# A change to a kernel

A Trainium2 kernel in raw Bass. Each change is traced through the code before it is run; then its result is given, and at the end why.

## The inputs

From the reference program:

~~~python
kernel_name = 'mk_xattn_ffn_d1_seqx_r8_2f834d'
~~~

The reference program's inputs, by name, type and shape:

~~~text
x: float32 [32, 128, 128]
ctx_1024: float32 [32, 128, 128]
L0_xattn_wq_w: float32 [16, 128, 8]
L0_xattn_wq_b: float32 [16, 8]
L0_xattn_wk_w: float32 [16, 128, 8]
L0_xattn_wk_b: float32 [16, 8]
L0_xattn_wv_w: float32 [16, 128, 8]
L0_xattn_wv_b: float32 [16, 8]
L0_xattn_wo_w: float32 [128, 128]
L0_xattn_wo_b: float32 [128]
L0_ffn_norm_w: float32 [128]
L0_ffn_w1: float32 [512, 128]
L0_ffn_w3: float32 [512, 128]
L0_ffn_w2: float32 [128, 512]
L0_ffn_gate_w: float32 [8, 128]
L0_ffn_a1: float32 [8, 16, 128]
L0_ffn_b1: float32 [8, 512, 16]
L0_ffn_a3: float32 [8, 16, 128]
L0_ffn_b3: float32 [8, 512, 16]
L0_ffn_a2: float32 [8, 16, 512]
L0_ffn_b2: float32 [8, 128, 16]
~~~

## The kernel

This version passes the check below. Parts that the changes do not touch are left out, as marked.

~~~python
from contextlib import ExitStack
import concourse.bass as bass
from concourse import mybir
F32 = mybir.dt.float32
F32R = mybir.dt.float32r
BF16 = mybir.dt.bfloat16
U32 = mybir.dt.uint32
ALU = mybir.AluOpType
ACT = mybir.ActivationFunctionType
AX_X = mybir.AxisListType.X
BATCH, SEQ, D = 32, 128, 128
HEADS, DK = 16, 8
FF, EXPERTS, RANK, TOP = 512, 8, 16, 2
ER = EXPERTS * RANK
P = 128
TILES = 4
BLK = TILES * SEQ
BLOCKS = BATCH // TILES
CHUNKS = FF // P
LN_EPS, RMS_EPS = 1e-5, 1e-6
LORA_SCALE = 32.0 / 16.0
STEPS = [(0, 0), (1, 0), (0, 1), (1, 1), (2, 0), (3, 0), (2, 1), (3, 1)]
NSTEPS = len(STEPS)
SECOND = [STEPS.index((c, 1)) for c in range(CHUNKS)]
SILU_RING = 4
AHEAD = 2
TERMS = ((0, 0), (0, 1), (1, 0))
class Signal:
    def __init__(self, sem, per_block):
        self.sem, self.per_block = sem, per_block
    def of(self, block, n=None):
        return block * self.per_block + (self.per_block if n is None else n)
def build_program(nc: bass.Bass, x, ctx_t, wq, wq_b, wkv, wkv_b, wo_t, wo_b, norm_w, gate_t, w1_t, w3_t,
                  w2_t, a1_t, a3_t, a2_t, b1, b3, b2, head_mask, identity, expert_iota, out):
    with ExitStack() as ctx:
        def sb(name, shape, dt=F32):
            return ctx.enter_context(nc.sbuf_tensor(name, shape, dt))
        def psum(name):
            return ctx.enter_context(nc.psum_tensor(name, [P, BLK], F32))
        def sem(name):
            return ctx.enter_context(nc.semaphore(name))
        def signal(name, per_block=1):
            return Signal(sem(name), per_block)
# ... lines 44 to 54 left out
        ident = sb("ident", [P, P])
# ... lines 56 to 71 left out
        w2a2 = [sb("w2a2_hi", [P, CHUNKS, D + ER], F32R), sb("w2a2_lo", [P, CHUNKS, D + ER], F32R)]
        b2_raw = sb("b2_raw", [P, D])
        b2_split = [sb("b2_hi", [P, D], F32R), sb("b2_lo", [P, D], F32R)]
# ... lines 75 to 94 left out
        x1 = [sb(f"x1_{i}", [P, TILES, D]) for i in range(3)]
# ... lines 96 to 110 left out
        w_first = [sb(f"w_first{i}", [P, TILES]) for i in range(2)]
# ... lines 112 to 114 left out
        masks = [sb(f"masks{i}", [P, TOP, BLK]) for i in range(2)]
# ... lines 116 to 118 left out
        act_first = sb("act_first", [P, CHUNKS, BLK])
        act_second = sb("act_second", [P, CHUNKS, BLK])
        scaled = sb("scaled", [P, 2, BLK])
        b_split = [sb("b_hi", [P, CHUNKS, BLK], F32R), sb("b_lo", [P, CHUNKS, BLK], F32R)]
        z_split = [sb("z_hi", [P, CHUNKS, BLK], F32R), sb("z_lo", [P, CHUNKS, BLK], F32R)]
        v_parts = sb("v_parts", [P, 2, BLK])
        v = sb("v", [P, BLK])
        v_split = [sb("v_hi", [P, BLK], F32R), sb("v_lo", [P, BLK], F32R)]
        o_t = sb("o_t", [P, BLK])
        y = sb("y", [P, TILES, D])
        h1_ps = [psum("h1_ps0"), psum("h1_ps1")]
        h3_ps = [psum("h3_ps0"), psum("h3_ps1")]
        z_ps, b_ps = psum("z_ps"), psum("b_ps")
        even_ps, odd_ps = psum("even_ps"), psum("odd_ps")
        def xn_t_bank(n):
            return h1_ps[0] if n < AHEAD else z_ps
        def kv_bank(n, half):
            return h3_ps[half] if n < AHEAD else (b_ps, z_ps)[half]
        def q_bank(n):
            return h1_ps[1] if n < AHEAD else odd_ps
        ktv_bank, o_bank = z_ps, b_ps
        heads_bank = wo_bank = logits_bank = y_bank = even_ps
        tok_bank = out_bank = odd_ps
        mask_bank, ratio_bank, u_bank = h1_ps, h1_ps[0], h3_ps
        ident_in = sem("ident_in")
        qkv_w_in = sem("qkv_w_in")
        attn_w_in = sem("attn_w_in")
        lora_w_in = sem("lora_w_in")
        hidden_w_in = sem("hidden_w_in")
        down_w_in = sem("down_w_in")
        const_pool = sem("const_pool")
        ident_bf_ready = sem("ident_bf_ready")
        wo_ready = sem("wo_ready")
        nw_ready = sem("nw_ready")
        gate_w_ready = sem("gate_w_ready")
        w_hi_ready = sem("w_hi_ready")
        w_lo_ready = sem("w_lo_ready")
        x_loaded = [signal("x_loaded0", 16), signal("x_loaded1", 16)]
        ctx_loaded = signal("ctx_loaded", 16)
        stats_done = signal("stats_done")
        mv_done = signal("mv_done")
        var_done = signal("var_done")
        rstd_done = signal("rstd_done")
        shift_done = signal("shift_done")
        xn_done = signal("xn_done")
# ... lines 164 to 200 left out
        w_first_done = signal("w_first_done")
# ... lines 202 to 216 left out
        silu_done = signal("silu_done", NSTEPS)
        act_done = signal("act_done", NSTEPS)
        mask_scaled = signal("mask_scaled")
        scaled_done = signal("scaled_done", CHUNKS - 1)
        scaled_last = signal("scaled_last")
        total_pair = signal("total_pair")
        total_done = signal("total_done", 2)
        b_hi_done = signal("b_hi_done", CHUNKS - 1)
        b_lo_pair = signal("b_lo_pair")
        b_lo_done = signal("b_lo_done", 2)
        z_hi_done = signal("z_hi_done", CHUNKS - 1)
        z_lo_pair = signal("z_lo_pair")
        z_lo_done = signal("z_lo_done", 2)
        a2z_mm = signal("a2z_mm")
        a2b_mm = signal("a2b_mm")
        v_part_done = signal("v_part_done", 2)
        v_done = signal("v_done")
        v_hi_done = signal("v_hi_done")
        v_lo_done = signal("v_lo_done")
        o_t_mm = signal("o_t_mm")
        o_t_done = signal("o_t_done")
        y_mm = signal("y_mm")
        y_done = signal("y_done")
        stored = signal("stored", 16)
        def tile4(ap):
            return ap[:].rearrange("p (t d) -> p t d", t=TILES)
        def flat(ap):
            return ap[:].rearrange("p t d -> p (t d)")
        def as_f32(ap):
            return ap.bitcast(F32)
        PARTS = (slice(0, 2), slice(2, 3), slice(3, 4))
        QKV_W_IN, ATTN_W_IN, LORA_W_IN, HIDDEN_W_IN, DOWN_W_IN = 4 * 16, 3 * 16, 5 * 16, 4 * 16, 3 * 16
        block = ctx.enter_context(nc.Block())
        @block.sync
        def _(sp):
            def load_x(n):
                if n >= 2:
                    sp.wait_ge(x1_done.sem, x1_done.of(n - 2))
                sp.dma_start(flat(x_in[n % 2]), x[:, n * BLK:(n + 1) * BLK]).then_inc(x_loaded[n % 2].sem, 16)
            def load_ctx(n):
                if n - 1 < AHEAD:
                    sp.wait_ge(kv_mm.sem, kv_mm.of(n - 1))
                else:
                    sp.wait_ge(ctx_lo_done.sem, ctx_lo_done.of(n - 1 - AHEAD))
                sp.dma_start(ctx_in[:], ctx_t[:, n * BLK:(n + 1) * BLK]).then_inc(ctx_loaded.sem, 16)
            def store(n):
                sp.wait_ge(y_done.sem, y_done.of(n))
                sp.dma_start(out[:, n * BLK:(n + 1) * BLK], flat(y)).then_inc(stored.sem, 16)
            load_x(0)
            sp.dma_start(wkv_sb[:], wkv).then_inc(qkv_w_in, 16)
            sp.dma_start(ident[:], identity).then_inc(ident_in, 16)
            sp.dma_start(wq_sb[:], wq).then_inc(qkv_w_in, 16)
            sp.dma_start(mask_sb[:], head_mask).then_inc(attn_w_in, 16)
            sp.dma_start(wo_raw[:], wo_t).then_inc(attn_w_in, 16)
            load_x(1)
            sp.dma_start(w13_raw[:, 0, :], w1_t).then_inc(hidden_w_in, 16)
            sp.dma_start(w13_raw[:, 1, :], w3_t).then_inc(hidden_w_in, 16)
            load_ctx(1)
            sp.dma_start(w2a2_raw[:, :, 0:D], w2_t.rearrange("(c p) d -> p c d", p=P)).then_inc(down_w_in, 16)
            sp.dma_start(w2a2_raw[:, :, D:D + ER], a2_t.rearrange("(c p) e -> p c e", p=P)).then_inc(down_w_in, 16)
            sp.dma_start(b2_raw[:], b2).then_inc(down_w_in, 16)
            load_x(2)
            load_ctx(2)
            for b in range(BLOCKS):
                if b + 3 < BLOCKS:
                    load_x(b + 3)
                    load_ctx(b + 3)
                if b > 0:
                    store(b - 1)
            store(BLOCKS - 1)
            sp.wait_ge(stored.sem, stored.of(BLOCKS - 1))
        @block.tensor
        def _(pe):
            def turn(dst, src):
                for t in range(TILES):
                    mm = nc.tensor.transpose(dst[:, t * P:(t + 1) * P], src(t), ident[:])
                return mm
            def by_tile(dst, stationary, moving, n=P):
                for t in range(TILES):
                    mm = nc.tensor.matmul(dst[:, t * n:(t + 1) * n], stationary(t), moving(t), start=True, stop=True)
                return mm
            def turn_x(n):
                if n >= AHEAD + 1:
                    pe.wait_ge(v_part_done.sem, v_part_done.of(n - 3, 1))
                elif n == 1:
                    pe.wait_ge(xn_t_done.sem, xn_t_done.of(0))
                pe.wait_ge(xn_done.sem, xn_done.of(n))
                turn(xn_t_bank(n), lambda t: xn[:, t, :]).then_inc(xn_t_mm.sem, 1)
            def keys_values_ahead(n, half):
                if n > 0:
                    pe.wait_ge(kv_done.sem, kv_done.of(n - 1, half + 1))
                pe.wait_ge(ctx_loaded.sem, ctx_loaded.of(n))
                for j in range(2):
                    t = 2 * half + j
                    mm = nc.tensor.matmul(kv_bank(n, half)[:, j * 2 * P:(j + 1) * 2 * P],
                                          ctx_in[:, t * SEQ:(t + 1) * SEQ], wkv_sb[:], start=True, stop=True)
                mm.then_inc(kv_mm.sem, 1)
            def keys_values(n, half):
                if half == 0:
                    pe.wait_ge(ctx_hi_done.sem, ctx_hi_done.of(n - AHEAD))
                    pe.wait_ge(ctx_lo_done.sem, ctx_lo_done.of(n - AHEAD))
                    if n >= AHEAD + 1:
                        pe.wait_ge(v_part_done.sem, v_part_done.of(n - 3))
                else:
                    pe.wait_ge(xn_t_done.sem, xn_t_done.of(n))
                for j in range(2):
                    t = 2 * half + j
                    for i, (w, m) in enumerate(TERMS):
                        mm = nc.tensor.matmul(kv_bank(n, half)[:, j * 2 * P:(j + 1) * 2 * P],
                                              ctx_split[m][:, t * SEQ:(t + 1) * SEQ], wkv_split[w][:],
                                              start=(i == 0), stop=(i == 2))
                mm.then_inc(kv_mm.sem, 1)
            def queries(n):
                if n >= AHEAD + 1:
                    pe.wait_ge(o_t_done.sem, o_t_done.of(n - 3))
                elif n == AHEAD:
                    pe.wait_ge(t_lo_done.sem, t_lo_done.of(0))
                elif n == 1:
                    pe.wait_ge(q_t_done.sem, q_t_done.of(0))
                pe.wait_ge(xn_t_done.sem, xn_t_done.of(n))
                nc.tensor.matmul(q_bank(n)[:], wq_sb[:], xn_t[:], start=True, stop=True).then_inc(q_mm.sem, 1)
            def keys_times_values(n):
                pe.wait_ge(kv_done.sem, kv_done.of(n))
                if n == 1:
                    pe.wait_ge(ktv_done.sem, ktv_done.of(0))
                by_tile(ktv_bank, lambda t: kv[:, t, 0:P], lambda t: kv[:, t, P:2 * P]).then_inc(ktv_mm.sem, 1)
            def attention_out(n):
                pe.wait_ge(q_t_done.sem, q_t_done.of(n))
                pe.wait_ge(ktv_done.sem, ktv_done.of(n))
                if n == 1:
                    pe.wait_ge(o_shifted.sem, o_shifted.of(0))
                by_tile(o_bank, lambda t: q_t[:, t * P:(t + 1) * P], lambda t: ktv[:, t, :]).then_inc(o_mm.sem, 1)
            def turn_heads(n):
                pe.wait_ge(heads_done.sem, heads_done.of(n))
                if n > 0:
                    pe.wait_ge(logits_done.sem, logits_done.of(n - 1))
                turn(heads_bank, lambda t: heads[:, t, :]).then_inc(heads_t_mm.sem, 1)
            def project(n):
                pe.wait_ge(heads_t_done.sem, heads_t_done.of(n))
                by_tile(wo_bank, lambda t: heads_t[:, t * P:(t + 1) * P], lambda t: wo_sb[:]).then_inc(wo_mm.sem, 1)
            def turn_tok(n):
                if n + 1 < BLOCKS:
                    if n >= 1:
                        pe.wait_ge(q_t_done.sem, q_t_done.of(n + 1))
                else:
                    pe.wait_ge(o_t_done.sem, o_t_done.of(n - 2))
                pe.wait_ge(tok_done.sem, tok_done.of(n))
                turn(tok_bank, lambda t: tok[:, t, :]).then_inc(tok_t_mm.sem, 1)
            def gate(n):
                if n >= 2:
                    pe.wait_ge(y_done.sem, y_done.of(n - 2))
                else:
                    pe.wait_ge(x1_done.sem, x1_done.of(n))
                pe.wait_ge(tok_t_done.sem, tok_t_done.of(n))
                by_tile(logits_bank, lambda t: tok_t[:, t * P:(t + 1) * P], lambda t: gate_sb[:], EXPERTS)\
                    .then_inc(logits_mm.sem, 1)
            def spread_masks(n):
                for k in range(TOP):
                    if n == 0:
                        pe.wait_ge((xn_t_done, q_t_done)[k].sem, (xn_t_done, q_t_done)[k].of(1))
                    else:
                        pe.wait_ge(silu_done.sem, silu_done.of(n - 1, 7 + k))
                    pe.wait_ge(spread_done.sem, spread_done.of(n, k + 1))
                    by_tile(mask_bank[k], lambda t: spread[:, k, t].rearrange("p e r -> p (e r)"),
                            lambda t: ident_bf[:]).then_inc(masks_mm.sem, 1)
            def turn_ratio(n):
                pe.wait_ge(masks_done.sem, masks_done.of(n, 1))
                pe.wait_ge(e_gap_done.sem, e_gap_done.of(n))
                turn(ratio_bank, lambda t: e_gap[:, t:t + 1].to_broadcast([P, P])).then_inc(ratio_mm.sem, 1)
            def lora_in(n, s):
                if n == 0:
                    pe.wait_ge(kv_done.sem, kv_done.of(1, s + 1))
                else:
                    pe.wait_ge(act_done.sem, act_done.of(n - 1, 7 + s))
                if s == 0:
                    pe.wait_ge(t_hi_done.sem, t_hi_done.of(n))
                    pe.wait_ge(t_lo_done.sem, t_lo_done.of(n))
                for i, (w, m) in enumerate(TERMS):
                    mm = nc.tensor.matmul(u_bank[s][:], a13[w][:, s, :], t_split[n % 2][m][:], start=(i == 0),
                                          stop=(i == 2))
                mm.then_inc(u_mm.sem, 1)
            def hidden(b, n, halves=(0, 1)):
                c, k = STEPS[n]
                cols = slice(c * P, (c + 1) * P)
                for s in halves:
# ... lines 402 to 420 left out
                    for i, (w, m) in enumerate(((0, 0), (1, 0), (0, 1))):
                        if s == 0 and n == 0 and m == 1:
                            pe.wait_ge(um_first_lo.sem, um_first_lo.of(b))
                        mm = nc.tensor.matmul(banks[n % 2][:], b13[w][:, s, cols], um[k][m][:, s, :], start=False,
                                              stop=(i == 2), skip_group_check=True)
                    mm.then_inc(done.sem, 1)
            def a2_product(b, c, k):
                if c == 0:
# ... lines 429 to 432 left out
                    else:
                        pe.wait_ge(v_part_done.sem, v_part_done.of(b - 1))
                bank, split, lo_pair, lo_done, done = ((z_ps, z_split, z_lo_pair, z_lo_done, a2z_mm),
                                                       (b_ps, b_split, b_lo_pair, b_lo_done, a2b_mm))[k]
                if c < 2:
                    pe.wait_ge(lo_pair.sem, lo_pair.of(b))
                else:
                    pe.wait_ge(lo_done.sem, lo_done.of(b, c - 1))
                for i, (w, m) in enumerate(TERMS):
                    mm = nc.tensor.matmul(bank[:], w2a2[w][:, c, D:D + ER], split[m][:, c, :],
                                          start=(c == 0 and i == 0), stop=(c == CHUNKS - 1 and i == 2),
                                          skip_group_check=True)
                if c == CHUNKS - 1:
                    mm.then_inc(done.sem, 1)
            def w2_product(b, c):
                if c == 0:
                    if b + 1 < BLOCKS:
                        pe.wait_ge(t_hi_done.sem, t_hi_done.of(b + 1))
                        pe.wait_ge(t_lo_done.sem, t_lo_done.of(b + 1))
                    else:
                        pe.wait_ge(o_t_done.sem, o_t_done.of(b - 1))
                for i, (w, m) in enumerate(TERMS):
                    nc.tensor.matmul(out_bank[:], w2a2[w][:, c, 0:D], z_split[m][:, c, :], start=(c == 0 and i == 0),
                                     stop=False, skip_group_check=True)
            def b2_product(b):
                pe.wait_ge(v_hi_done.sem, v_hi_done.of(b))
                pe.wait_ge(v_lo_done.sem, v_lo_done.of(b))
                for i, (w, m) in enumerate(TERMS):
                    mm = nc.tensor.matmul(out_bank[:], b2_split[w][:], v_split[m][:], start=False, stop=(i == 2),
                                          skip_group_check=True)
                mm.then_inc(o_t_mm.sem, 1)
            def tail(b):
                pe.wait_ge(o_t_done.sem, o_t_done.of(b))
                if b + 2 < BLOCKS:
                    pe.wait_ge(x1_done.sem, x1_done.of(b + 2))
                elif b + 1 < BLOCKS:
                    pe.wait_ge(logits_done.sem, logits_done.of(b + 1))
                else:
                    pe.wait_ge(y_done.sem, y_done.of(b - 1))
                turn(y_bank, lambda t: o_t[:, t * P:(t + 1) * P]).then_inc(y_mm.sem, 1)
            pe.wait_ge(qkv_w_in, QKV_W_IN)
            keys_values_ahead(0, 0)
            pe.wait_ge(ident_in, 16)
            turn_x(0)
            keys_values_ahead(0, 1)
# ... lines 478 to 499 left out
            for b in range(BLOCKS):
# ... lines 501 to 535 left out
                a2_product(b, 0, 1)
                a2_product(b, 0, 0)
                a2_product(b, 1, 1)
                a2_product(b, 1, 0)
                if late:
                    spread_masks(b + 1)
                w2_product(b, 0)
                w2_product(b, 1)
                if late:
                    lora_in(b + 1, 0)
                    lora_in(b + 1, 1)
                a2_product(b, 2, 1)
                a2_product(b, 2, 0)
                if late:
                    w2_product(b, 2)
                    turn_ratio(b + 1)
                a2_product(b, 3, 1)
                a2_product(b, 3, 0)
                if not late:
                    w2_product(b, 2)
                w2_product(b, 3)
            b2_product(BLOCKS - 1)
            tail(BLOCKS - 1)
        @block.scalar
        def _(sc):
            def normalise(dst, src, scale, bias, done):
                for t in range(TILES):
                    op = nc.scalar.activation(dst[:, t, :], src[:, t, :], ACT.Identity, bias=bias[:, t:t + 1],
                                              scale=scale[:, t:t + 1])
                op.then_inc(done.sem, 1)
            def normal_x(n):
                sc.wait_ge(shift_done.sem, shift_done.of(n))
                normalise(xn, x_in[n % 2], rstd, shift, xn_done)
            def x_turned(n):
                sc.wait_ge(xn_t_mm.sem, xn_t_mm.of(n))
                nc.scalar.copy(xn_t[:], xn_t_bank(n)[:]).then_inc(xn_t_done.sem, 1)
            def ctx_high(n):
                sc.wait_ge(ctx_loaded.sem, ctx_loaded.of(n))
                sc.wait_ge(kv_mm.sem, kv_mm.of(n - 1))
                nc.scalar.copy(ctx_split[0][:], ctx_in[:]).then_inc(ctx_hi_done.sem, 1)
            def queries(n):
                sc.wait_ge(q_mm.sem, q_mm.of(n))
                nc.scalar.activation(q_t[:], q_bank(n)[:], ACT.Identity, bias=bq_sb[:, 0:1]).then_inc(q_t_done.sem, 1)
            def exp_o(n):
                sc.wait_ge(o_shifted.sem, o_shifted.of(n))
                nc.scalar.activation(e_o[:], e_o[:], ACT.Exp).then_inc(o_exp.sem, 1)
            def heads_turned(n):
                sc.wait_ge(heads_t_mm.sem, heads_t_mm.of(n))
                nc.scalar.copy(heads_t[:], heads_bank[:]).then_inc(heads_t_done.sem, 1)
            def normal_tok(n):
                sc.wait_ge(shift2_done.sem, shift2_done.of(n))
                normalise(tok, x1[n % 3], rstd2, shift2, tok_done)
            def tok_turned(n):
                sc.wait_ge(tok_t_mm.sem, tok_t_mm.of(n))
                nc.scalar.copy(t_split[n % 2][0][:], tok_bank[:]).then_inc(t_hi_done.sem, 1)
                nc.scalar.copy(tok_t[:], tok_bank[:]).then_inc(tok_t_done.sem, 1)
            def exp_gap(n):
                sc.wait_ge(gap_done.sem, gap_done.of(n))
                nc.scalar.activation(e_gap[:], gap[:], ACT.Exp).then_inc(e_gap_done.sem, 1)
            def spread_onehot(n, k):
                done = (onehot_done, onehot_diff)[k]
                sc.wait_ge(done.sem, done.of(n))
                src = onehot[:, 2 * k].unsqueeze(3).to_broadcast([P, TILES, EXPERTS, RANK])
                nc.scalar.copy(spread[:, k], src).then_inc(spread_done.sem, 1)
            def mask(n, k):
                sc.wait_ge(masks_mm.sem, masks_mm.of(n, k + 1))
                if n >= 2:
                    sc.wait_ge(v_part_done.sem, v_part_done.of(n - 2, k + 1))
                nc.scalar.copy(masks[n % 2][:, k, :], mask_bank[k][:]).then_inc(masks_done.sem, 1)
            def ratio_turned(n):
                sc.wait_ge(ratio_mm.sem, ratio_mm.of(n))
                if n >= 1:
                    sc.wait_ge(scaled_done.sem, scaled_done.of(n - 1))
                    sc.wait_ge(scaled_last.sem, scaled_last.of(n - 1))
                nc.scalar.copy(ratio[:], ratio_bank[:]).then_inc(ratio_done.sem, 1)
            def um_high(n, k):
                sc.wait_ge(umf_done.sem, umf_done.of(n, 2 * k + 2))
                nc.scalar.copy(um[k][0][:], umf[k][:]).then_inc(um_hi_done.sem, 1)
            def silu_step(b, n):
                sc.wait_ge(h1_mm.sem, h1_mm.of(b, n + 1))
                nc.scalar.activation(silu[:, n % SILU_RING, :], h1_ps[n % 2][:], ACT.Silu).then_inc(silu_done.sem, 1)
            def b_high(b, part):
                sc.wait_ge(act_done.sem, act_done.of(b, SECOND[part + 1] + 1))
                nc.scalar.copy(b_split[0][:, PARTS[part], :], act_second[:, PARTS[part], :]).then_inc(b_hi_done.sem, 1)
            def z_high(b, part):
                if part == 0:
                    sc.wait_ge(total_pair.sem, total_pair.of(b))
                else:
                    sc.wait_ge(total_done.sem, total_done.of(b, part))
                nc.scalar.copy(z_split[0][:, PARTS[part], :], act_first[:, PARTS[part], :]).then_inc(z_hi_done.sem, 1)
            def v_high(b):
                sc.wait_ge(v_done.sem, v_done.of(b))
                nc.scalar.copy(v_split[0][:], v[:]).then_inc(v_hi_done.sem, 1)
            def output_t(b):
                sc.wait_ge(o_t_mm.sem, o_t_mm.of(b))
                nc.scalar.copy(o_t[:], out_bank[:]).then_inc(o_t_done.sem, 1)
            sc.dma_start(ctx_in[:], ctx_t[:, 0:BLK]).then_inc(ctx_loaded.sem, 16)
            sc.dma_start(bkv_sb[:], wkv_b.partition_broadcast(P)).then_inc(qkv_w_in, 16)
            sc.dma_start(bq_sb[:], wq_b).then_inc(qkv_w_in, 16)
# ... lines 635 to 657 left out
            sc.wait_ge(down_w_in, DOWN_W_IN)
            nc.scalar.copy(w2a2[0][:], w2a2_raw[:]).then_inc(w_hi_ready, 1)
            spread_onehot(0, 0)
            spread_onehot(0, 1)
            exp_gap(0)
            nc.scalar.activation(b2_split[0][:], b2_raw[:], ACT.Identity, scale=LORA_SCALE).then_inc(w_hi_ready, 1)
            mask(0, 0)
            mask(0, 1)
            nc.scalar.copy(wkv_split[0][:], wkv_sb[:]).then_inc(w_hi_ready, 1)
            um_high(0, 0)
            ratio_turned(0)
            um_high(0, 1)
            ctx_high(2)
            for b in range(BLOCKS):
# ... lines 672 to 695 left out
                silu_step(b, 5)
                if b + 3 < BLOCKS:
                    ctx_high(b + 3)
                silu_step(b, 6)
                silu_step(b, 7)
                b_high(b, 1)
                if late:
                    spread_onehot(b + 1, 0)
                    spread_onehot(b + 1, 1)
                b_high(b, 2)
                z_high(b, 1)
                z_high(b, 2)
                if late:
                    mask(b + 1, 0)
                    mask(b + 1, 1)
                    exp_gap(b + 1)
                if early:
                    exp_o(b + 2)
                if late:
                    um_high(b + 1, 0)
                    ratio_turned(b + 1)
                    um_high(b + 1, 1)
            v_high(BLOCKS - 1)
            output_t(BLOCKS - 1)
        @block.vector
        def _(ve):
            def moments(src, st, mean_var, st_sig, mv_sig, n):
                for t in range(TILES):
                    op = nc.vector.bn_stats(st[:, t, :], src[:, t, :])
                op.then_inc(st_sig.sem, 1)
                ve.wait_ge(st_sig.sem, st_sig.of(n))
                nc.vector.memset(carrier[:], 0.0)
                for t in range(TILES):
                    op = nc.vector.bn_aggr(mean_var[:, t, :], st[:, t, :])
                op.then_inc(mv_sig.sem, 1)
            def normalise(dst, src, mean_var, rs, rstd_sig, n, done):
                ve.wait_ge(rstd_sig.sem, rstd_sig.of(n))
                for t in range(TILES):
                    op = nc.vector.tensor_scalar(dst[:, t, :], src[:, t, :], mean_var[:, t, 0:1], rs[:, t:t + 1],
                                                 ALU.subtract, ALU.mult)
                op.then_inc(done.sem, 1)
            def moments_x(n):
                ve.wait_ge(x_loaded[n % 2].sem, x_loaded[n % 2].of(n // 2))
                if n > 0:
                    ve.wait_ge(shift_done.sem, shift_done.of(n - 1))
                moments(x_in[n % 2], stats, mv, stats_done, mv_done, n)
            def keys_values(n, half):
                ve.wait_ge(kv_mm.sem, kv_mm.of(n, half + 1))
                nc.vector.tensor_tensor(kv[:, 2 * half:2 * half + 2, :],
                                        kv_bank(n, half)[:].rearrange("p (t d) -> p t d", t=2),
                                        bkv_sb[:].unsqueeze(1).to_broadcast([P, 2, 2 * P]), ALU.add)\
                    .then_inc(kv_done.sem, 1)
            def mask_ktv(n):
                ve.wait_ge(ktv_mm.sem, ktv_mm.of(n))
                nc.vector.tensor_tensor(ktv[:], tile4(ktv_bank), mask_sb[:].unsqueeze(1).to_broadcast([P, TILES, P]),
                                        ALU.mult).then_inc(ktv_done.sem, 1)
            def shift_o(n):
                ve.wait_ge(o_mm.sem, o_mm.of(n))
                o = o_bank[:].rearrange("p (g k) -> p g k", k=DK)
                nc.vector.tensor_reduce(top_o[:], o, AX_X, ALU.max).then_inc(top_o_done.sem, 1)
                ve.wait_ge(top_o_done.sem, top_o_done.of(n))
                if n > 0:
                    ve.wait_ge(heads_done.sem, heads_done.of(n - 1))
                nc.vector.tensor_tensor(e_o[:], o, top_o[:].unsqueeze(2).to_broadcast([P, TILES * HEADS, DK]),
                                        ALU.subtract).then_inc(o_shifted.sem, 1)
            def sum_exp(n):
                ve.wait_ge(o_exp.sem, o_exp.of(n))
                nc.vector.tensor_reduce(sum_o[:], e_o[:], AX_X, ALU.add).then_inc(sum_o_done.sem, 1)
                ve.wait_ge(sum_o_done.sem, sum_o_done.of(n))
                nc.vector.reciprocal(rec_o[:], sum_o[:]).then_inc(rec_o_done.sem, 1)
            def residual(n):
                ve.wait_ge(wo_mm.sem, wo_mm.of(n))
                nc.vector.tensor_tensor(x1[n % 3][:], tile4(wo_bank), x_in[n % 2][:], ALU.add).then_inc(x1_done.sem, 1)
            def moments_x1(n):
                ve.wait_ge(x1_done.sem, x1_done.of(n))
                moments(x1[n % 3], stats2, mv2, stats2_done, mv2_done, n)
            def tok_low(n):
                ve.wait_ge(t_hi_done.sem, t_hi_done.of(n))
                ve.wait_ge(tok_t_done.sem, tok_t_done.of(n))
                nc.vector.tensor_tensor(t_split[n % 2][1][:], tok_bank[:], as_f32(t_split[n % 2][0][:]), ALU.subtract)\
                    .then_inc(t_lo_done.sem, 1)
            def top_logits(n):
                ve.wait_ge(logits_mm.sem, logits_mm.of(n))
                nc.vector.tensor_copy(flat(logits), logits_bank[:, 0:TILES * EXPERTS]).then_inc(logits_done.sem, 1)
                ve.wait_ge(logits_done.sem, logits_done.of(n))
                nc.vector.memset(carrier[:], 0.0)
                for t in range(TILES):
                    op = nc.vector.max(top_l[:, t, :], logits[:, t, :])
                op.then_inc(top_l_done.sem, 1)
                ve.wait_ge(top_l_done.sem, top_l_done.of(n))
                nc.vector.tensor_tensor(gap[:], top_l[:, :, 1], top_l[:, :, 0], ALU.subtract).then_inc(gap_done.sem, 1)
            def onehots(n):
                for t in range(TILES):
                    op = nc.vector.max_index(top_i[:, t, :], top_l[:, t, :], logits[:, t, :])
                op.then_inc(top_i_done.sem, 1)
                ve.wait_ge(top_i_done.sem, top_i_done.of(n))
                for k in range(TOP):
                    op = nc.vector.tensor_tensor(onehot[:, k], iota_sb[:].unsqueeze(1).to_broadcast([P, TILES, EXPERTS]),
                                                 top_i[:, :, k:k + 1].to_broadcast([P, TILES, EXPERTS]), ALU.is_equal)
                op.then_inc(onehot_done.sem, 1)
                ve.wait_ge(onehot_done.sem, onehot_done.of(n))
                nc.vector.tensor_tensor(onehot[:, 2], onehot[:, 1], onehot[:, 0], ALU.subtract)\
                    .then_inc(onehot_diff.sem, 1)
            def first_weight(n):
                ve.wait_ge(e_gap_done.sem, e_gap_done.of(n))
                nc.vector.tensor_scalar(den[:], e_gap[:], 1.0, None, ALU.add).then_inc(den_done.sem, 1)
                ve.wait_ge(den_done.sem, den_done.of(n))
                nc.vector.reciprocal(w_first[n % 2][:], den[:]).then_inc(w_first_done.sem, 1)
            def mask_u(n, k):
                if n > 0 and k == 1:
                    ve.wait_ge(um_diff_lo.sem, um_diff_lo.of(n - 1))
                ve.wait_ge(masks_done.sem, masks_done.of(n, k + 1))
                for s in range(2):
                    ve.wait_ge(u_mm.sem, u_mm.of(n, s + 1))
                    nc.vector.tensor_tensor(umf[k][:, s, :], u_bank[s][:], masks[n % 2][:, k, :], ALU.mult)\
                        .then_inc(umf_done.sem, 1)
            def um_low(n):
                ve.wait_ge(um_hi_done.sem, um_hi_done.of(n, 1))
                nc.vector.tensor_tensor(um[0][1][:], umf[0][:], as_f32(um[0][0][:]), ALU.subtract)\
                    .then_inc(um_first_lo.sem, 1)
            def act_step(b, n):
                c, k = STEPS[n]
                if b > 0 and k == 0 and c < 2:
                    ve.wait_ge(z_lo_pair.sem, z_lo_pair.of(b - 1))
                if b > 0 and k == 1 and c < 2:
                    ve.wait_ge(b_lo_pair.sem, b_lo_pair.of(b - 1))
                if b > 0 and k == 1 and c == 2:
                    ve.wait_ge(scaled_done.sem, scaled_done.of(b - 1))
                ve.wait_ge(silu_done.sem, silu_done.of(b, n + 1))
                ve.wait_ge(h3_mm.sem, h3_mm.of(b, n + 1))
                nc.vector.tensor_tensor((act_first, act_second)[k][:, c, :], silu[:, n % SILU_RING, :],
                                        h3_ps[n % 2][:], ALU.mult).then_inc(act_done.sem, 1)
            def scale_last(b):
                ve.wait_ge(total_pair.sem, total_pair.of(b))
                ve.wait_ge(act_done.sem, act_done.of(b))
                nc.vector.tensor_tensor(scaled[:, 1, :], act_second[:, 3, :], ratio[:], ALU.mult)\
                    .then_inc(scaled_last.sem, 1)
            def total(b, c):
                if c == 2:
                    ve.wait_ge(scaled_done.sem, scaled_done.of(b))
                else:
                    ve.wait_ge(scaled_last.sem, scaled_last.of(b))
                nc.vector.tensor_tensor(act_first[:, c, :], act_first[:, c, :], scaled[:, c - 2, :], ALU.add)\
                    .then_inc(total_done.sem, 1)
            def b_low(b, part):
                ve.wait_ge(b_hi_done.sem, b_hi_done.of(b, part + 1))
                nc.vector.tensor_tensor(b_split[1][:, PARTS[part], :], act_second[:, PARTS[part], :],
                                        as_f32(b_split[0][:, PARTS[part], :]), ALU.subtract).then_inc(b_lo_done.sem, 1)
            def z_low(b, part):
                ve.wait_ge(z_hi_done.sem, z_hi_done.of(b, part + 1))
                nc.vector.tensor_tensor(z_split[1][:, PARTS[part], :], act_first[:, PARTS[part], :],
                                        as_f32(z_split[0][:, PARTS[part], :]), ALU.subtract).then_inc(z_lo_done.sem, 1)
            def v_part(b, k):
                done = (a2z_mm, a2b_mm)[k]
                ve.wait_ge(done.sem, done.of(b))
                if k == 1:
                    ve.wait_ge(mask_scaled.sem, mask_scaled.of(b))
                elif b > 0:
                    ve.wait_ge(v_done.sem, v_done.of(b - 1))
                nc.vector.tensor_tensor(v_parts[:, k, :], (z_ps, b_ps)[k][:], masks[b % 2][:, k, :], ALU.mult)\
                    .then_inc(v_part_done.sem, 1)
            def v_sum(b):
                ve.wait_ge(v_part_done.sem, v_part_done.of(b))
                nc.vector.tensor_tensor(v[:], v_parts[:, 0, :], v_parts[:, 1, :], ALU.add).then_inc(v_done.sem, 1)
            def v_low(b):
                ve.wait_ge(v_hi_done.sem, v_hi_done.of(b))
                nc.vector.tensor_tensor(v_split[1][:], v[:], as_f32(v_split[0][:]), ALU.subtract)\
                    .then_inc(v_lo_done.sem, 1)
            def finish(b):
                ve.wait_ge(y_mm.sem, y_mm.of(b))
                ve.wait_ge(w_first_done.sem, w_first_done.of(b))
                if b > 0:
                    ve.wait_ge(stored.sem, stored.of(b - 1))
                for t in range(TILES):
                    op = nc.vector.scalar_tensor_tensor(out=y[:, t, :], in0=y_bank[:, t * P:(t + 1) * P],
                                                        scalar=w_first[b % 2][:, t:t + 1], in1=x1[b % 3][:, t, :],
                                                        op0=ALU.mult, op1=ALU.add)
                op.then_inc(y_done.sem, 1)
            def low(i, split, raw, scale):
                ve.wait_ge(w_hi_ready, i + 1)
                if scale is None:
                    op = nc.vector.tensor_tensor(split[1][:], raw[:], as_f32(split[0][:]), ALU.subtract)
                else:
                    op = nc.vector.scalar_tensor_tensor(out=split[1][:], in0=raw[:], scalar=scale,
                                                        in1=as_f32(split[0][:]), op0=ALU.mult, op1=ALU.subtract)
                op.then_inc(w_lo_ready, 1)
            moments_x(0)
            ve.wait_ge(ident_in, 16)
            nc.vector.tensor_copy(ident_bf[:], ident[:]).then_inc(ident_bf_ready, 1)
            normalise(xn, x_in[0], mv, rstd, rstd_done, 0, xn_done)
            ve.wait_ge(qkv_w_in, QKV_W_IN)
# ... lines 887 to 891 left out
            nc.vector.scalar_tensor_tensor(out=wo_sb[:], in0=bo_sb[:], scalar=1.0 / HEADS, in1=wo_raw[:],
                                           op0=ALU.mult, op1=ALU.add).then_inc(wo_ready, 1)
            ve.wait_ge(xn_t_mm.sem, xn_t_mm.of(0))
            normalise(xn, x_in[1], mv, rstd, rstd_done, 1, xn_done)
            shift_o(0)
            ve.wait_ge(lora_w_in, LORA_W_IN)
            nc.vector.tensor_scalar(nw_sb[:], nw_raw[:], (1.0 + RMS_EPS) ** -0.5, None, ALU.mult).then_inc(nw_ready, 1)
            sum_exp(0)
            keys_values(1, 0)
            keys_values(1, 1)
            ve.wait_ge(nw_ready, 1)
            nc.vector.tensor_scalar(gate_sb[:], gate_raw[:], nw_sb[:, 0:1], None, ALU.mult).then_inc(gate_w_ready, 1)
            residual(0)
            moments_x1(0)
# ... lines 906 to 923 left out
            for b in range(BLOCKS):
# ... lines 925 to 948 left out
                if early:
                    shift_o(b + 2)
                if late:
                    onehots(b + 1)
                act_step(b, 6)
                act_step(b, 7)
                scale_last(b)
                total(b, 2)
                total(b, 3)
                b_low(b, 1)
                b_low(b, 2)
                z_low(b, 1)
                z_low(b, 2)
                if late:
                    mask_u(b + 1, 0)
                if early:
                    sum_exp(b + 2)
                if late:
                    um_low(b + 1)
                    mask_u(b + 1, 1)
                    first_weight(b + 1)
                v_part(b, 0)
                v_part(b, 1)
            v_sum(BLOCKS - 1)
            v_low(BLOCKS - 1)
            finish(BLOCKS - 1)
        @block.gpsimd
        def _(pool):
            def inverse_root(mean_var, var_out, neg, rs, sh, var_sig, rstd_sig, shift_sig, n, eps):
                nc.gpsimd.tensor_tensor(neg[:], mean_var[:, :, 0], minus_one[:], ALU.mult)
                nc.gpsimd.tensor_tensor(var_out[:], mean_var[:, :, 1], eps[:], ALU.add).then_inc(var_sig.sem, 1)
                pool.wait_ge(var_sig.sem, var_sig.of(n))
                nc.gpsimd.tensor_tensor(rs[:], var_out[:], minus_half[:], ALU.pow).then_inc(rstd_sig.sem, 1)
                pool.wait_ge(rstd_sig.sem, rstd_sig.of(n))
                nc.gpsimd.tensor_tensor(sh[:], neg[:], rs[:], ALU.mult).then_inc(shift_sig.sem, 1)
            def rstd_x(n):
                pool.wait_ge(mv_done.sem, mv_done.of(n))
                if n > 0:
                    pool.wait_ge(xn_done.sem, xn_done.of(n - 1))
                inverse_root(mv, var_eps, neg_mean, rstd, shift, var_done, rstd_done, shift_done, n, eps_ln)
            def rstd_x1(n):
                pool.wait_ge(mv2_done.sem, mv2_done.of(n))
                if n > 0:
                    pool.wait_ge(tok_done.sem, tok_done.of(n - 1))
                inverse_root(mv2, var_eps2, neg_mean2, rstd2, shift2, var2_done, rstd2_done, shift2_done, n, eps_rms)
            def ctx_low(n):
                pool.wait_ge(ctx_hi_done.sem, ctx_hi_done.of(n - AHEAD))
                nc.gpsimd.tensor_tensor(ctx_split[1][:], ctx_in[:], as_f32(ctx_split[0][:]), ALU.subtract)\
                    .then_inc(ctx_lo_done.sem, 1)
            def norm_heads(n):
                pool.wait_ge(rec_o_done.sem, rec_o_done.of(n))
                nc.gpsimd.tensor_tensor(heads[:].rearrange("p t (h k) -> p (t h) k", k=DK), e_o[:],
                                        rec_o[:].unsqueeze(2).to_broadcast([P, TILES * HEADS, DK]), ALU.mult)\
                    .then_inc(heads_done.sem, 1)
            def um_low(n):
                pool.wait_ge(um_hi_done.sem, um_hi_done.of(n))
                nc.gpsimd.tensor_tensor(um[1][1][:], umf[1][:], as_f32(um[1][0][:]), ALU.subtract)\
                    .then_inc(um_diff_lo.sem, 1)
            def scale_mask(b):
                pool.wait_ge(umf_done.sem, umf_done.of(b))
                pool.wait_ge(ratio_done.sem, ratio_done.of(b))
                nc.gpsimd.tensor_tensor(masks[b % 2][:, 1, :], masks[b % 2][:, 1, :], ratio[:], ALU.mult)\
                    .then_inc(mask_scaled.sem, 1)
            def v_sum(b):
                pool.wait_ge(v_part_done.sem, v_part_done.of(b))
                nc.gpsimd.tensor_tensor(v[:], v_parts[:, 0, :], v_parts[:, 1, :], ALU.add).then_inc(v_done.sem, 1)
            def v_low(b):
                pool.wait_ge(v_hi_done.sem, v_hi_done.of(b))
                nc.gpsimd.tensor_tensor(v_split[1][:], v[:], as_f32(v_split[0][:]), ALU.subtract)\
                    .then_inc(v_lo_done.sem, 1)
            def scale_step(b, c):
                if c == 0 and b > 0:
                    pool.wait_ge(total_done.sem, total_done.of(b - 1))
                pool.wait_ge(act_done.sem, act_done.of(b, SECOND[c] + 1))
                nc.gpsimd.tensor_tensor(scaled[:, c % 2, :], act_second[:, c, :], ratio[:], ALU.mult)\
                    .then_inc(scaled_done.sem, 1)
            def total_first(b):
                pool.wait_ge(scaled_done.sem, scaled_done.of(b, 2))
                nc.gpsimd.tensor_tensor(act_first[:, 0:2, :], act_first[:, 0:2, :], scaled[:], ALU.add)\
                    .then_inc(total_pair.sem, 1)
            def b_low(b):
                pool.wait_ge(b_hi_done.sem, b_hi_done.of(b, 1))
                nc.gpsimd.tensor_tensor(b_split[1][:, PARTS[0], :], act_second[:, PARTS[0], :],
                                        as_f32(b_split[0][:, PARTS[0], :]), ALU.subtract).then_inc(b_lo_pair.sem, 1)
            def z_low(b):
                pool.wait_ge(z_hi_done.sem, z_hi_done.of(b, 1))
                nc.gpsimd.tensor_tensor(z_split[1][:, PARTS[0], :], act_first[:, PARTS[0], :],
                                        as_f32(z_split[0][:, PARTS[0], :]), ALU.subtract).then_inc(z_lo_pair.sem, 1)
            nc.gpsimd.memset(eps_ln[:], LN_EPS)
            nc.gpsimd.memset(eps_rms[:], LN_EPS * RMS_EPS / (1.0 + RMS_EPS))
# ... lines 1039 to 1070 left out
_OUT = "out_dram"
def kernel(**inputs):
# ... lines 1073 to 1077 left out
    def heads_side_by_side(w):
        return w.transpose(1, 0, 2).reshape(D, HEADS * DK)
# ... lines 1080 to 1101 left out
    for name, value in arrays.items():
        value = np.ascontiguousarray(value)
        feed[f"in_{name}_dram"] = value
        args.append(nc.dram_tensor(f"in_{name}_dram", value.shape, mybir.dt.from_np(value.dtype), kind="ExternalInput").ap())
    args.append(nc.dram_tensor(_OUT, (SEQ, BATCH * D), F32, kind="ExternalOutput").ap())
# ... lines 1107 to 1110 left out
~~~

## The check

Each version is built for the chip and then run in the instruction-level simulator with its race detector on. The run must end, and the outputs must be finite and agree with the reference within bounds. A version can fail by a data race, a semaphore race, a deadlock, NaN or inf, wrong values, a read of memory that it has not written, or a refusal by the build. The simulator fills memory that was never written with NaN and refuses most reads of bytes that still belong to an earlier tile.

## Change 1, to the kernel above

~~~diff
--- before.py
+++ after.py
@@ -238,6 +238,15 @@
         y_mm = signal("y_mm")
         y_done = signal("y_done")
         stored = signal("stored", 16)
+        last_v_part = sem("last_v_part")
+        last_v = sem("last_v")
+        last_v_hi = sem("last_v_hi")
+        last_v_lo = sem("last_v_lo")
+        last_o_t_mm = sem("last_o_t_mm")
+        last_o_t = sem("last_o_t")
+        last_y_mm = sem("last_y_mm")
+        last_y = sem("last_y")
+        last_stored = sem("last_stored")
         def tile4(ap):
             return ap[:].rearrange("p (t d) -> p t d", t=TILES)
         def flat(ap):
@@ -245,6 +254,10 @@
         def as_f32(ap):
             return ap.bitcast(F32)
         PARTS = (slice(0, 2), slice(2, 3), slice(3, 4))
+        LAST = BLOCKS - 1
+        HALF = BLK // 2
+        def half(i):
+            return slice(i * HALF, (i + 1) * HALF)
         QKV_W_IN, ATTN_W_IN, LORA_W_IN, HIDDEN_W_IN, DOWN_W_IN = 4 * 16, 3 * 16, 5 * 16, 4 * 16, 3 * 16
         block = ctx.enter_context(nc.Block())
         @block.sync
@@ -283,8 +296,12 @@
                     load_ctx(b + 3)
                 if b > 0:
                     store(b - 1)
-            store(BLOCKS - 1)
-            sp.wait_ge(stored.sem, stored.of(BLOCKS - 1))
+            for i in range(2):
+                sp.wait_ge(last_y, i + 1)
+                sp.dma_start(out[:, LAST * BLK + i * HALF:LAST * BLK + (i + 1) * HALF], flat(y)[:, half(i)])\
+                    .then_inc(last_stored, 16)
+            sp.wait_ge(stored.sem, stored.of(LAST - 1))
+            sp.wait_ge(last_stored, 32)
         @block.tensor
         def _(pe):
             def turn(dst, src):
@@ -554,8 +571,19 @@
                 if not late:
                     w2_product(b, 2)
                 w2_product(b, 3)
-            b2_product(BLOCKS - 1)
-            tail(BLOCKS - 1)
+            for i in range(2):
+                pe.wait_ge(last_v_hi, i + 1)
+                pe.wait_ge(last_v_lo, i + 1)
+                for j, (w, m) in enumerate(TERMS):
+                    mm = nc.tensor.matmul(out_bank[:, half(i)], b2_split[w][:], v_split[m][:, half(i)], start=False,
+                                          stop=(j == 2), skip_group_check=True)
+                mm.then_inc(last_o_t_mm, 1)
+            pe.wait_ge(y_done.sem, y_done.of(LAST - 1))
+            for i in range(2):
+                pe.wait_ge(last_o_t, i + 1)
+                for t in (2 * i, 2 * i + 1):
+                    mm = nc.tensor.transpose(y_bank[:, t * P:(t + 1) * P], o_t[:, t * P:(t + 1) * P], ident[:])
+                mm.then_inc(last_y_mm, 1)
         @block.scalar
         def _(sc):
             def normalise(dst, src, scale, bias, done):
@@ -715,8 +743,12 @@
                     um_high(b + 1, 0)
                     ratio_turned(b + 1)
                     um_high(b + 1, 1)
-            v_high(BLOCKS - 1)
-            output_t(BLOCKS - 1)
+            for i in range(2):
+                sc.wait_ge(last_v, i + 1)
+                nc.scalar.copy(v_split[0][:, half(i)], v[:, half(i)]).then_inc(last_v_hi, 1)
+            for i in range(2):
+                sc.wait_ge(last_o_t_mm, i + 1)
+                nc.scalar.copy(o_t[:, half(i)], out_bank[:, half(i)]).then_inc(last_o_t, 1)
         @block.vector
         def _(ve):
             def moments(src, st, mean_var, st_sig, mv_sig, n):
@@ -854,13 +886,6 @@
                     ve.wait_ge(v_done.sem, v_done.of(b - 1))
                 nc.vector.tensor_tensor(v_parts[:, k, :], (z_ps, b_ps)[k][:], masks[b % 2][:, k, :], ALU.mult)\
                     .then_inc(v_part_done.sem, 1)
-            def v_sum(b):
-                ve.wait_ge(v_part_done.sem, v_part_done.of(b))
-                nc.vector.tensor_tensor(v[:], v_parts[:, 0, :], v_parts[:, 1, :], ALU.add).then_inc(v_done.sem, 1)
-            def v_low(b):
-                ve.wait_ge(v_hi_done.sem, v_hi_done.of(b))
-                nc.vector.tensor_tensor(v_split[1][:], v[:], as_f32(v_split[0][:]), ALU.subtract)\
-                    .then_inc(v_lo_done.sem, 1)
             def finish(b):
                 ve.wait_ge(y_mm.sem, y_mm.of(b))
                 ve.wait_ge(w_first_done.sem, w_first_done.of(b))
@@ -967,11 +992,34 @@
                     um_low(b + 1)
                     mask_u(b + 1, 1)
                     first_weight(b + 1)
-                v_part(b, 0)
-                v_part(b, 1)
-            v_sum(BLOCKS - 1)
-            v_low(BLOCKS - 1)
-            finish(BLOCKS - 1)
+                if late:
+                    v_part(b, 0)
+                    v_part(b, 1)
+            ve.wait_ge(a2z_mm.sem, a2z_mm.of(LAST))
+            ve.wait_ge(a2b_mm.sem, a2b_mm.of(LAST))
+            ve.wait_ge(mask_scaled.sem, mask_scaled.of(LAST))
+            ve.wait_ge(v_done.sem, v_done.of(LAST - 1))
+            for i in range(2):
+                for k in range(2):
+                    op = nc.vector.tensor_tensor(v_parts[:, k, half(i)], (z_ps, b_ps)[k][:, half(i)],
+                                                 masks[LAST % 2][:, k, half(i)], ALU.mult)
+                op.then_inc(last_v_part, 1)
+                ve.wait_ge(last_v_part, i + 1)
+                nc.vector.tensor_tensor(v[:, half(i)], v_parts[:, 0, half(i)], v_parts[:, 1, half(i)], ALU.add)\
+                    .then_inc(last_v, 1)
+            for i in range(2):
+                ve.wait_ge(last_v_hi, i + 1)
+                nc.vector.tensor_tensor(v_split[1][:, half(i)], v[:, half(i)], as_f32(v_split[0][:, half(i)]),
+                                        ALU.subtract).then_inc(last_v_lo, 1)
+            ve.wait_ge(w_first_done.sem, w_first_done.of(LAST))
+            ve.wait_ge(stored.sem, stored.of(LAST - 1))
+            for i in range(2):
+                ve.wait_ge(last_y_mm, i + 1)
+                for t in (2 * i, 2 * i + 1):
+                    op = nc.vector.scalar_tensor_tensor(out=y[:, t, :], in0=y_bank[:, t * P:(t + 1) * P],
+                                                        scalar=w_first[LAST % 2][:, t:t + 1],
+                                                        in1=x1[LAST % 3][:, t, :], op0=ALU.mult, op1=ALU.add)
+                op.then_inc(last_y, 1)
         @block.gpsimd
         def _(pool):
             def inverse_root(mean_var, var_out, neg, rs, sh, var_sig, rstd_sig, shift_sig, n, eps):
~~~

### Trace

1. The diff, hunk by hunk.
- Hunk 1 adds nine semaphores, `last_v_part` to `last_stored`.
- Hunk 2 defines `LAST` = 7, `HALF` = 256, `half(0)` = 0:256, `half(1)` = 256:512.
- Hunk 3 (sync) replaces `store(7)` by two DMAs from halves of `y`, both adding 16 to `last_stored`; the final waits are `stored` >= 112 and `last_stored` >= 32.
- Hunk 4 (tensor) replaces `b2_product(7)` and `tail(7)` by halves: three matmuls per half into `out_bank` (`odd_ps`), two transposes per half into `y_bank` (`even_ps`).
- Hunk 5 (scalar) replaces `v_high(7)` and `output_t(7)` by half copies: `v` to `v_split[0]`, `out_bank` to `o_t`.
- Hunk 6 deletes the vector helpers `v_sum` and `v_low`.
- Hunk 7 (vector) runs `v_part` only when `late`, and does block 7's `v_parts`, `v`, `v_split[1]` and `y` in halves, reading `z_ps`, `b_ps`, `y_bank`.

2. Geometry. Each PSUM tensor is `[P, BLK]` fp32: 512 x 4 = 2048 bytes per partition. Eight tensors fill eight banks, one each. `half(0)` is bytes 0 to 1023 and `half(1)` bytes 1024 to 2047 of the same bank, on all 128 partitions and so in all four quadrants. Memory does not grow; nine more semaphores are few against the 256 on the core, of which some are reserved. The line defining `late` is left out; its printed uses with `b + 1` fit b = 0 to 6.

3. Vector, first part. The four waits are `a2z_mm` >= 8, `a2b_mm` >= 8, `mask_scaled` >= 8 and `v_done` >= 7, the union of the waits of `v_part(7, 0)` and `v_part(7, 1)`. The a2 signals come from `a2_product(7, 3, k)` through `if c == CHUNKS - 1: mm.then_inc(done.sem, 1)`. Trip i = 0: two products into `v_parts[:, k, 0:256]`, `last_v_part` = 1, wait >= 1, add into `v[:, 0:256]`, `last_v` = 1. Trip i = 1 repeats on 256:512 with counts of 2. Each product has one PSUM input only. The same-engine read of `v_parts` is behind `ve.wait_ge(last_v_part, i + 1)`. Does another engine touch `z_ps` or `b_ps` then? After `a2_product(7, 3, 0)` the tensor stream writes only `odd_ps` and `even_ps`, so both banks have a single reader.

4. Increments that vanish: the block 7 increments of `v_part_done` (15, 16), `v_done`, `v_hi_done`, `v_lo_done`, `o_t_mm`, `o_t_done`, `y_mm`, `y_done` (each 8) and `stored` (128). Who among the printed lines still needs them? `a2_product` waits on `v_part_done.of(b - 1)`, at most 14. `w2_product(7, 0)` waits on `o_t_done.of(6)` = 7. `gate` needs `y_done.of(5)` at most. The removed vector `v_sum(7)` and `v_low(7)` were the block 7 waiters on 16 and 8. Parts of `a2_product`, `hidden`, the loops and the gpsimd schedule are left out and are not traced. No printed wait is stranded.

5. The chain of new counts. Scalar: wait `last_v` 1, copy, `last_v_hi` = 1; wait 2, copy, `last_v_hi` = 2. Vector: wait `last_v_hi` 1, subtract, `last_v_lo` = 1; then 2. Tensor: half 0 needs hi and lo >= 1 and gives `last_o_t_mm` = 1; half 1 needs 2 and gives 2. Scalar copies give `last_o_t` 1, 2; transposes give `last_y_mm` 1, 2; vector gives `last_y` 1, 2; DMAs bring `last_stored` to 32. Each wait is met by an instruction that does not stand behind it, so no cycle forms. Each compute semaphore has one incrementing engine, with a strict FIFO queue or in-order matmuls.

6. Reuse from block 6. May the scalar copy overwrite `v_split[0]` while `b2_product(6)` reads it? `v_high(7)` waited only on `v_done`; the new copy waits on `last_v`, which follows `a2z_mm` >= 8, issued at the end of trip 7 and so after the loop's earlier matmuls. The position of `b2_product(6)` is in left-out lines. For `y`, `ve.wait_ge(stored.sem, stored.of(LAST - 1))` = 112 covers the store of block 6. For `y_bank`, `pe.wait_ge(y_done.sem, y_done.of(LAST - 1))` = 7 is the wait of the last branch of `tail`.

7. Accumulation flags. `w2_product(7, 0)` has `start=(c == 0 and i == 0)` and writes all 512 columns, setting their written-bits. The new matmuls have `start=False` and add onto columns 0:256, then 256:512. No start falls between them on `odd_ps`. The arithmetic per column is that of `b2_product`.

8. `out_bank`, across engines. Scalar, i = 0: `sc.wait_ge(last_o_t_mm, i + 1)` passes at 1, then `nc.scalar.copy(o_t[:, half(i)], out_bank[:, half(i)])` reads `odd_ps` bytes 0 to 1023. Tensor, i = 1: three matmuls write `out_bank[:, 256:512]` after only `last_v_hi` >= 2 and `last_v_lo` >= 2. Is the read ordered against these writes?
- Read before writes would need a tensor wait on `last_o_t` >= 1. That wait appears only in the transpose loop, after both halves are issued. `last_v_hi` = 2 comes from the scalar copy that precedes the PSUM read in the queue, so it says nothing of that read. `last_v_lo` = 2 comes from the vector engine, which has not waited on `last_o_t`.
- Writes before read would need `last_o_t_mm` >= 2; the first copy waits for 1.
The two are unordered. The Trainium skill, PSUM — Partial Sum Buffer, states that two engines on one bank and quadrant collide even at different addresses, and that guards go by bank, not by address. The old `output_t(7)` read the bank only after all writes through `o_t_mm`. This is a PSUM bank conflict: TensorE write against ScalarE read on `odd_ps`.

9. `y_bank`, across engines. Vector, i = 0, waits `last_y_mm` >= 1 and reads `even_ps` columns 0:256. Tensor, i = 1, waits `last_o_t` >= 2 and transposes into columns 256:512. No tensor wait on `last_y` exists, and the vector wait is for 1, not 2. A second unordered pair on one bank, downstream of step 8.

10. Stores. DMA i reads `flat(y)[:, half(i)]` after `last_y` >= i + 1; tiles 2i and 2i+1 cover exactly those columns. Destination columns: 7 x 512 = 3584 to 3839, then 3840 to 4095, inside the 4096 of `out`. Two DMAs share `last_stored`: could a partial count pass? The only wait is for 32, the full total of both. `stored` >= 112 is its new final total.

11. Weighing. Counts, data reuse, flags and stores close in steps 3 to 7 and 10; no deadlock or semaphore race shows in the printed lines. Two bank conflicts remain, and both lack an ordering on every schedule, though the bytes are disjoint. The `odd_ps` pair of step 8 is met first, the `even_ps` pair after it. The forecast is a data race reported as a PSUM bank conflict on `out_bank`; a pass would need the detector to track bytes only.

Verdict before the run: it fails with a data race (chance of passing: 10 in 100).

### Result

The version failed with a data race.

~~~text
PsumBankConflict: PSUM bank conflict (core 0): Activation READ(odd_ps) and the earlier PE WRITE(odd_ps) both use PSUM bank 7, partitions 0-31, and nothing orders them: the earlier instruction is PE instruction #1375 and engine Activation is only synchronized with PE instructions through #1372.
Prior Instruction I-2001 :  PE Matmult out=[dt.float32@odd_ps_set+256:[[512, 128], [1, 256]]] in=[dt.float32r@v_hi_set+256:[[512, 128], [1, 256]], dt.float32r@b2_lo_set:[[128, 128], [1, 128]]] start_tensor_calc=False stop_tensor_calc=True tile_size=(128, 128) tile_position=(0, 0)  update:S[last_o_t_mm]++1
Current Instruction I-2615 : ACT TensorCopy wait:S[last_o_t_mm]>=1 out=[dt.float32@o_t_set:[[512, 128], [1, 256]]] in=[dt.float32@odd_ps_set:[[512, 128], [1, 256]]]  update:S[last_o_t]++1
~~~

## Trying a fix

Step 8 found it: PE #1375 (I-2001) writes `odd_ps_set+256`, while I-2615 reads `odd_ps_set` on `last_o_t_mm>=1`, synchronized only through #1372. A repair must wait for both halves' writes before the first read; step 9's `even_ps` pair needs the same.

~~~diff
--- before.py
+++ after.py
@@ -748,5 +748,5 @@
                 nc.scalar.copy(v_split[0][:, half(i)], v[:, half(i)]).then_inc(last_v_hi, 1)
             for i in range(2):
-                sc.wait_ge(last_o_t_mm, i + 1)
+                sc.wait_ge(last_o_t_mm, 2)
                 nc.scalar.copy(o_t[:, half(i)], out_bank[:, half(i)]).then_inc(last_o_t, 1)
         @block.vector
@@ -1015,5 +1015,5 @@
             ve.wait_ge(stored.sem, stored.of(LAST - 1))
             for i in range(2):
-                ve.wait_ge(last_y_mm, i + 1)
+                ve.wait_ge(last_y_mm, 2)
                 for t in (2 * i, 2 * i + 1):
                     op = nc.vector.scalar_tensor_tensor(out=y[:, t, :], in0=y_bank[:, t * P:(t + 1) * P],
~~~

A count of 2 comes from the last write of each bank, so every read of `odd_ps` and `even_ps` follows all writes there. No cycle forms: the second half's matmuls need only `last_v_hi` and `last_v_lo`, and the second transposes need only `last_o_t`, none of which needs a later read. Copies, sums and stores stay in halves. What remains is a reuse hazard from block 6 resting on left-out lines, which looks unlikely. Chance of passing: 90 in 100.

The patched version passed the check.

The pass confirms the repair on `odd_ps`; the `even_ps` wait was not tested alone, and the patched version was not run on a chip. It cures the fault, but half 0's copy no longer overlaps half 1's matmuls, nor its final sum the second transposes; separate banks would allow both overlaps, but `w2_product(7, c)` accumulates all 512 columns into one bank and would have to be split too. "A repair must wait for both halves' writes before the first read" is too strict: a tensor wait on `last_o_t` >= 1 before half 1's matmuls, and one on `last_y` >= 1 before the second transposes, would order the two pairs as well (not run). "need only `last_o_t`" omits `y_done` >= 7 before the transposes. The forecast's view of block 6 reuse guessed at left-out lines.

## Why change 1 failed

The deciding rule is in the Trainium skill, PSUM — Partial Sum Buffer: guard by bank and quadrant, not by address. Before the change, `output_t` waited on `o_t_mm` and `finish` on `y_mm`, each raised by the last write of that stage to its bank.

A chip would be harmed whenever the two accesses overlap in time: by that page the run ends with status 1004 and colliding reads mostly return wrong data (not run).

The trace in hindsight. Step 8 decided it: it named the exact pair and excluded both orders. Step 4 is incomplete: besides `v_sum(7)` and `v_low(7)`, the removed `b2_product(7)`, `v_high(7)`, `output_t(7)`, `tail(7)`, `finish(7)` and `store(7)` also waited on block 7 counts, of 8. The result settles step 11's doubt: disjoint bytes in one bank and quadrant are enough for a report. Step 9's `even_ps` conflict was not reported and was not run alone; the patched version orders that bank as well. Step 2 inferred `late` from its uses, and steps 4 and 6 rested on left-out lines (loop bodies, gpsimd schedule, place of `b2_product(6)`); the patched version leaves those lines and the waits on earlier blocks as they were, so in the simulator nothing was stranded there.

To carry over. When a matmul-then-evacuate stage is split into column halves for pipelining, check whether the halves share one 2 KiB PSUM bank on the same quadrants. If they do, the read of the first half must be ordered against the writes of the second, or the halves need separate banks.
